# A change to a kernel

A Trainium2 kernel in raw Bass. Each change is traced through the code before it is run; then its result is given, and at the end why.

## The inputs

The reference program's inputs, by name, type and shape:

~~~text
L0_attn_x: float32 [1, 2048, 512]
L0_attn_W_qkv: float32 [512, 1536]
L0_attn_b_qkv: float32 [1536]
L0_attn_W_out: float32 [512, 512]
L0_attn_b_out: float32 [512]
L0_ffn_W1: float32 [2048, 512]
L0_ffn_W2: float32 [512, 2048]
L0_ffn_W3: float32 [2048, 512]
L0_c: float32 [1, 512]
L0_wmod: float32 [512, 3072]
L1_attn_Wq: float32 [512, 512]
L1_attn_bq: float32 [512]
L1_attn_Wk: float32 [512, 512]
L1_attn_bk: float32 [512]
L1_attn_Wv: float32 [512, 512]
L1_attn_bv: float32 [512]
L1_attn_Wo: float32 [512, 512]
L1_attn_bo: float32 [512]
L1_ffn_gate_w: float32 [1408, 512]
L1_ffn_up_w: float32 [1408, 512]
L1_ffn_down_w: float32 [512, 1408]
L1_ffn_gate_s: float32 [1408]
L1_ffn_up_s: float32 [1408]
L1_ffn_down_s: float32 [512]
L1_c: float32 [1, 512]
L1_wmod: float32 [512, 3072]
~~~

## The kernel

This version passes the check below. Parts that the changes do not touch are left out, as marked.

~~~python
from contextlib import ExitStack
import concourse.bass as bass
from concourse import mybir
F32 = mybir.dt.float32
F32R = mybir.dt.float32r
BF16 = mybir.dt.bfloat16
ALU = mybir.AluOpType
ACT = mybir.ActivationFunctionType
AX_X = mybir.AxisListType.X
P = 128
S = 2048
D = 512
# ... lines 13 to 15 left out
KT = D // P
T = S // P
NB = S // 512
# ... lines 19 to 26 left out
def build_program(nc, a, out):
    with ExitStack() as whole:
# ... lines 29 to 31 left out
        def sem(ctx, name):
            def give_back():
                nc.clear_and_free_semaphores(held.pop(id(ctx)))
                nc.all_engine_barrier()
            if id(ctx) not in held:
                held[id(ctx)] = []
                if ctx is not whole:
                    ctx.callback(give_back)
            held[id(ctx)].append(nc.alloc_semaphore(name))
            return held[id(ctx)][-1]
        def dram(name, shape, dt=F32):
            return nc.dram_tensor(name, shape, dt).ap()
        stored = sem(whole, "output_stored")
        banks = whole.enter_context(nc.psum_tensor("banks", [P, 8, 512], F32))
        bank = [banks[:, i, :] for i in range(8)]
        ident = sb(whole, "ident", [P, P])
        hadamard = sb(whole, "hadamard", [P, P], F32R)
        mod_cols = sb(whole, "mod_cols", [P, 2, 6, KT])
        tokens_a = sb(whole, "tokens_a", [P, T, D])
        early = sb(whole, "early_weights", [P, KT * D])
        early_loaded = sem(whole, "early_loaded")
# ... lines 53 to 59 stand in the diff
        w2_mixed = dram("w2_mixed", [H0, D])
        gates = dram("gates", [2 * 2, D])
        max_dram = dram("max_dram", [2, 2 * 4 * TB, P])
        def tile_rows(ap):
            return ap.rearrange("(t p) d -> p t d", p=P)
        def load_early_projection(sp, w, layer):
            sp.dma_start(early_square, tile_rows(w)).then_inc(early_loaded, 16)
            sp.dma_start(early_gate[:], gates[2 * layer:2 * layer + 1, :].broadcast_to([P, D])).then_inc(early_loaded, 16)
        def load_early_pair(sp, gate_w, up_w):
            for m, w in enumerate((gate_w, up_w)):
                sp.dma_start(early_pair[:, m, :, :], tile_rows(w)[:, :, 0:2 * P]).then_inc(early_loaded, 16)
        class Norm:
            def __init__(self, ctx, tag, src, shift, scale, ht_hi, ht_lo, used=None, zbufs=2, alloc=None, z=None, places=(0,) * NB, casts=False, z_of=None, h_of=None, ht_of=None):
                alloc = alloc or (lambda *what: sb(ctx, *what))
                self.used = used
                self.places, self.casts = places, casts
                self.src, self.shift, self.scale, self.ht = src, shift, scale, (ht_hi, ht_lo)
                self.stats = alloc(tag + "stats", [P, TB, 6])
                self.mv = alloc(tag + "mv", [P, 2, TB, 2])
                self.ve = alloc(tag + "ve", [P, 2, TB])
                self.std = alloc(tag + "std", [P, 2, TB])
# ... lines 81 to 86 left out
                self.ht_of = ht_of or (lambda b: [half[:, :, self.cols(b)] for half in self.ht])
# ... lines 88 to 99 left out
            def half_stats_vector(self, dve, b, half):
                for t in (2 * half, 2 * half + 1):
                    nc.vector.bn_stats(self.stats[:, t, :], self.src(b, t)).then_inc(self.stats_done, 1)
            def stats_vector(self, dve, b, halves=(0, 1)):
                q, base = b % 2, 10 * b
                for half in halves:
                    self.half_stats_vector(dve, b, half)
# ... lines 107 to 116 left out
            def z_vector(self, dve, b):
# ... lines 118 to 123 left out
                for t in range(TB):
                    nc.vector.tensor_scalar(self.z_of(b)[:, t, :], self.src(b, t), self.mv[:, q, t, 0:1],
                                            self.rstd[:, q, t:t + 1], ALU.subtract,
                                            ALU.mult).then_inc(self.z_ready, 1)
# ... lines 128 to 156 left out
            def split_vector(self, dve, b):
                for k in range(KT):
# ... lines 159 to 163 left out
                    nc.vector.tensor_tensor(self.ht_of(b)[1][:, k, :], self.h_of(b)[:, i % 2, :],
                                            self.ht_of(b)[0][:, k, :], ALU.subtract).then_inc(self.ht_ready, 1)
# ... lines 166 to 177 left out
            return mm
        def project_out(ctx, alloc, tag, next_w, bias, src, src_ready, res_ready, there, raw=early_square):
            gate = early_gate[:]
            w_hi = alloc(tag + "w_hi", [P, KT, D], F32R)
            w_lo = alloc(tag + "w_lo", [P, KT, D], F32R)
            c_hi = alloc(tag + "c_hi", [P, 2, G, 2 * P], F32R)
            c_lo = alloc(tag + "c_lo", [P, 2, G, 2 * P], F32R)
            bias_row = alloc(tag + "bias", [P, D])
            bias_loaded = sem(ctx, tag + "bias_loaded")
            gated = sem(ctx, tag + "w_gated_s")
            bias_gated = sem(ctx, tag + "bias_gated")
            w_hi_s = sem(ctx, tag + "w_hi_s")
            merged = sem(ctx, tag + "merged")
            w_ready = sem(ctx, tag + "w_ready")
            hi_s = sem(ctx, tag + "c_hi_s")
            c_ready = sem(ctx, tag + "c_ready")
            xb_ready = sem(ctx, tag + "xb_ready")
            proj = sem(ctx, tag + "proj")
            x_ready = sem(ctx, tag + "x_ready")
            class Parts:
                ready = x_ready
                parts_ready = c_ready
                multiplied = proj
                def sync(sp):
                    sp.dma_start(bias_row[:], bias.broadcast_to([P, D])).then_inc(bias_loaded, 16)
                def next_sync(sp):
                    sp.wait_ge(w_ready, KT)
                    load_early_pair(sp, *next_w)
                def weights_scalar(act):
                    for k in range(KT):
                        act.wait_ge(gated, k + 1)
                        nc.scalar.copy(w_hi[:, k, :], raw[:, k, :]).then_inc(w_hi_s, 1)
                def bias_vector(dve):
                    dve.wait_ge(bias_loaded, 16)
                    nc.vector.tensor_tensor(bias_row[:], bias_row[:], gate, ALU.mult).then_inc(bias_gated, 1)
                def merged_tensor(pe, k, left):
                    nc.tensor.matmul(bank[2 + k][:], left, raw[:, k, :], start=True, stop=True).then_inc(merged, 1)
                def merged_scalar(act):
                    for k in range(KT):
                        act.wait_ge(merged, k + 1)
                        nc.scalar.copy(w_hi[:, k, :], bank[2 + k][:]).then_inc(w_hi_s, 1)
                def merged_vector(dve, ks):
                    for k in ks:
                        dve.wait_ge(w_hi_s, k + 1)
                        nc.vector.tensor_tensor(w_lo[:, k, :], bank[2 + k][:], w_hi[:, k, :], ALU.subtract).then_inc(w_ready, 1)
                def weights_vector(dve):
                    def lo(k):
                        dve.wait_ge(w_hi_s, k + 1)
                        nc.vector.tensor_tensor(w_lo[:, k, :], raw[:, k, :], w_hi[:, k, :], ALU.subtract).then_inc(w_ready, 1)
                    dve.wait_ge(early_loaded, there)
                    for k in range(KT):
                        nc.vector.tensor_tensor(raw[:, k, :], raw[:, k, :], gate, ALU.mult).then_inc(gated, 1)
                        if k:
                            lo(k - 1)
                    lo(KT - 1)
                    dve.wait_ge(bias_loaded, 16)
                    nc.vector.tensor_tensor(bias_row[:], bias_row[:], gate, ALU.mult).then_inc(bias_gated, 1)
                def bias_gpsimd(pool):
                    pool.wait_ge(bias_gated, 1)
# ... lines 237 to 257 stand in the diff
                    src_ready(act, i // 2)
                    if i >= 2:
                        act.wait_ge(proj, 2 * (i - 1))
                    nc.scalar.copy(c_hi[:, i % 2, :, :], Parts.half(i)).then_inc(hi_s, 1)
                def lo_vector(dve, i):
                    dve.wait_ge(hi_s, i + 1)
                    nc.vector.tensor_tensor(c_lo[:, i % 2, :, :], Parts.half(i), c_hi[:, i % 2, :, :],
                                            ALU.subtract).then_inc(c_ready, 1)
                def tensor(pe, i):
                    pe.wait_ge(c_ready, i + 1)
                    for t in range(2):
                        n = 2 * i + t
                        if n >= 4:
                            pe.wait_ge(x_ready, n - 3)
                        c = slice(P * t, P * t + P)
                        for g in range(G):
                            if n == 0:
                                pe.wait_ge(w_ready, g + 1)
                            mm = product(bank[2 + n % 4][:], lambda _: (c_hi[:, i % 2, g, c], c_lo[:, i % 2, g, c]),
                                         lambda _: (w_hi[:, g, :], w_lo[:, g, :]), 1, first=(g == 0), last=(g == G - 1))
                        mm.then_inc(proj, 1)
# ... lines 279 to 283 left out
            return Parts
        def nothing(engine, b, part):
            pass
        def projection_and_norm(out_p, norm, ffn, more_tensor=nothing, more_vector=nothing, prepared=1, behind=None):
            def tensor(pe):
                for b in range(NB):
                    for part in range(2):
                        if b + 1 < NB:
                            more_tensor(pe, b + 1, part)
                        out_p.tensor(pe, 2 * b + part)
# ... lines 294 to 296 left out
            def scalar(act):
                if prepared > 1:
                    act.wait_ge(out_p.parts_ready, prepared)
                for b in range(NB):
                    if 2 * b + 1 >= prepared:
                        out_p.hi_scalar(act, 2 * b + 1)
                    if b:
                        norm.std_scalar(act, b - 1)
                    if b + 1 < NB:
                        out_p.hi_scalar(act, 2 * b + 2)
# ... lines 307 to 313 left out
            def statistics(dve, b):
                dve.wait_ge(out_p.ready, TB * (b + 1))
                norm.stats_vector(dve, b)
                norm.z_vector(dve, b)
            def vector(dve):
                for b in range(NB):
                    if 2 * b + 1 >= prepared:
                        out_p.lo_vector(dve, 2 * b + 1)
                    if b:
                        out_p.add_vector(dve, 2 * b - 1)
# ... lines 324 to 329 left out
                    out_p.add_vector(dve, 2 * b)
                    if b + 1 < NB:
                        out_p.lo_vector(dve, 2 * b + 2)
                        if b:
                            norm.split_vector(dve, b - 1)
                dve.wait_ge(out_p.ready, TB * NB - 2)
                norm.half_stats_vector(dve, NB - 1, 0)
                out_p.add_vector(dve, 2 * NB - 1)
                dve.wait_ge(out_p.ready, TB * NB)
                norm.stats_vector(dve, NB - 1, halves=(1,))
# ... lines 340 to 343 left out
        def feed_forward(ctx, alloc, first, tag, layer, there, gate_w, up_w, down_w, hidden, out_p, norm, used=None,
# ... lines 345 to 360 left out
            gate = tokens_b[:, 6656:6656 + D]
# ... lines 362 to 366 left out
            pieces = [half[:, :].rearrange("p (m k d) -> p m k d", m=4, k=KT) for half in (first, second)]
# ... lines 368 to 400 left out
            class Stage:
                upped, hidden_made, downed, added = up_mm, hid_s, down_mm, x_added
                units, blocks = ubase[-1], len(steps)
                def sync(sp):
                    sp.wait_ge(out_p.parts_ready, 2 * NB)
                    sp.dma_start(gate, gates[2 * layer + 1:2 * layer + 2, :].broadcast_to([P, D])).then_inc(gate_loaded, 16)
                    for s, seg in enumerate(segs):
# ... lines 408 to 414 left out
                        if s == 1 and next_w is not None:
                            sp.wait_ge(gu_ready, gu_before(1))
                            sp.dma_start(early_square, tile_rows(next_w)).then_inc(early_loaded, 16)
                        if s == 0 and not mixed:
                            sp.dma_start(gs[:], gate_s).then_inc(scales_loaded, 16)
                            sp.dma_start(us[:], up_s).then_inc(scales_loaded, 16)
                            sp.dma_start(drow, down_s.broadcast_to([P, D])).then_inc(scales_loaded, 16)
# ... lines 422 to 435 left out
                def tensor(pe, last_norm, behind):
# ... lines 437 to 446 left out
                    def up(k):
# ... lines 448 to 451 left out
                        for c in range(len(segs[s])):
# ... lines 453 to 455 left out
                            elif u == 1:
                                pe.wait_ge(out_p.ready, T - 2)
# ... lines 458 to 500 left out
                def first_weights_scalar(act):
                    act.wait_ge(early_loaded, there)
# ... lines 503 to 506 left out
                def first_weights_gpsimd(pool):
                    for piece, (m, ks) in enumerate(gu_pieces(0)):
                        pool.wait_ge(gu_hi, piece + 1)
                        nc.gpsimd.tensor_tensor(wl[m][0][:, ks, :], raws(0)[m][:, ks, :], wh[m][0][:, ks, :],
                                                ALU.subtract).then_inc(gu_ready, 1)
                def first_down_scalar(act):
                    act.wait_ge(out_p.multiplied, T)
# ... lines 514 to 564 left out
                def vector(dve, last_split, behind):
                    def down_halves(s):
                        if mixed:
                            dve.wait_ge(b_hi_s, s + 1)
                            nc.vector.tensor_tensor(dl[:, s % 2, :, :], raw_d, dh[:, s % 2, :, :], ALU.subtract).then_inc(b_ready, 1)
                        else:
                            dve.wait_ge(d_loaded, 16 * (s + 1))
                    def weights(s):
                        w = len(segs[s]) * P
                        for piece, (m, ks) in enumerate(gu_pieces(s)):
                            dve.wait_ge(gu_hi, gu_before(s) + piece + 1)
                            nc.vector.tensor_tensor(wl[m][s % 2][:, ks, 0:w], raws(s)[m][:, ks, 0:w],
                                                    wh[m][s % 2][:, ks, 0:w], ALU.subtract).then_inc(gu_ready, 1)
                        down_halves(s)
                    def down_weights(s, c):
# ... lines 580 to 585 left out
                        nc.vector.tensor_tensor(down[:, c, :], src, drow, ALU.mult).then_inc(down_s_, 1)
# ... lines 587 to 589 left out
                        nc.vector.tensor_tensor(dl[:, s % 2, c, :], down[:, c, :], dh[:, s % 2, c, :],
                                                ALU.subtract).then_inc(d_ready, 1)
                    def hidden_lo(k, c):
                        u = ubase[k] + c
                        dve.wait_ge(hh_s, u + 1)
                        nc.vector.tensor_tensor(hl[:, k % 2, c, :], act_[:, u % 2, :], hh[:, k % 2, c, :],
                                                ALU.subtract).then_inc(hl_s, 1)
# ... lines 597 to 607 left out
                    if mixed:
                        nc.vector.tensor_scalar(drow, gate, float(H0) ** -0.5, None, ALU.mult).then_inc(drow_ready, 1)
                    else:
                        dve.wait_ge(scales_loaded, 48)
                        nc.vector.tensor_tensor(drow, drow, gate, ALU.mult).then_inc(drow_ready, 1)
                    dve.wait_ge(drow_ready, 1)
                    late = None
                    for k, (s, b) in enumerate(steps):
# ... lines 616 to 622 left out
                        for c, ch in enumerate(segs[s]):
# ... lines 624 to 629 left out
                            if mixed:
                                nc.vector.tensor_tensor(act_[:, u % 2, :], up_bank, silu[:, u % 2, :],
                                                        ALU.mult).then_inc(hid_s, 1)
                            else:
                                nc.vector.scalar_tensor_tensor(out=act_[:, u % 2, :], in0=up_bank,
                                                               scalar=us[:, ch:ch + 1], in1=silu[:, u % 2, :],
                                                               op0=ALU.mult, op1=ALU.mult).then_inc(hid_s, 1)
# ... lines 637 to 657 left out
        def linear_projections(ctx, alloc, kv, k_sum, before):
            qt = tokens_b[:, :].rearrange("p (g t) -> p g t", g=G)
            ht = [[alloc(f"ht5_{part}{q}", [P, KT, 512], F32R) for part in ("hi", "lo")] for q in range(2)]
            w_hi = alloc("w5_hi", [P, 3, KT, D], F32R)
            w_lo = alloc("w5_lo", [P, 3, KT, D], F32R)
# ... lines 663 to 679 left out
            w_ready = sem(ctx, "w5_ready")
# ... lines 681 to 698 left out
            def load_decay(sp, b):
                sp.dma_start(decay_row[:], a["decay_row"][:, 512 * b:512 * b + 512].broadcast_to([P, 512])).then_inc(decay_loaded[b], 16)
            class Stage:
# ... lines 702 to 710 left out
                def first_scalar(act):
                    norm.h_scalar(act, 0)
                    act.wait_ge(early_loaded, QUERY1)
                    act.wait_ge(before.upped, before.units)
                    for k in range(KT):
                        nc.scalar.copy(w_hi[:, 0, k, :], w_raw[0][:, k, :]).then_inc(w_hi_ready, 1)
                def first_vector(dve):
                    norm.split_vector(dve, 0)
                def sync(sp):
                    sp.wait_ge(before.downed, TB * (before.blocks - NB))
                    sp.dma_start(bq[:], a["bq"]).then_inc(small_loaded, 16)
                    sp.dma_start(bk[:], a["bk"].broadcast_to([P, D])).then_inc(small_loaded, 16)
                    sp.dma_start(bv[:], a["bv"].broadcast_to([P, D])).then_inc(small_loaded, 16)
# ... lines 724 to 730 left out
                    sp.wait_ge(w_ready, KT)
# ... lines 732 to 735 left out
                def gpsimd(pool):
                    for k in range(KT):
                        pool.wait_ge(w_hi_ready, k + 1)
                        nc.gpsimd.tensor_tensor(w_lo[:, 0, k, :], w_raw[0][:, k, :], w_hi[:, 0, k, :],
                                                ALU.subtract).then_inc(w_ready, 1)
                    pool.wait_ge(early_loaded, OUT1)
                    for k in range(KT):
                        nc.gpsimd.tensor_tensor(early_square[:, k, :], early_square[:, k, :], early_gate[:], ALU.mult)
                def tensor(pe):
# ... lines 745 to 753 left out
                    def item(b, m):
# ... lines 755 to 761 left out
                        def chunk_ready(k):
                            pe.wait_ge(norm.ht_ready, KT * b + k + 1)
                            if b == 0:
                                pe.wait_ge(w_ready, k + 1)
                        dst = bank[2 + n % 4][:]
                        if m < G:
                            c = slice(P * m, P * m + P)
                            mm = product(dst, lambda k: (w_hi[:, 0, k, c], w_lo[:, 0, k, c]),
                                         lambda k: (norm.ht_of(b)[0][:, k, :], norm.ht_of(b)[1][:, k, :]), KT,
                                         before=chunk_ready if m == 0 else None)
                        else:
                            i = 1 + (m - G) % 2
                            if b == 0 and m < G + 2:
                                pe.wait_ge(w_ready, KT + i)
                            at = P * ((m - G) // 2)
                            c = slice(at, at + P)
                            mm = product(dst, lambda k: (norm.ht_of(b)[0][:, k, c], norm.ht_of(b)[1][:, k, c]),
                                         lambda k: (w_hi[:, i, k, :], w_lo[:, i, k, :]), KT)
# ... lines 780 to 786 left out
                def scalar(act):
# ... lines 788 to 802 left out
                    for i in (1, 2):
                        act.wait_ge(w_loaded[i], 16)
                        nc.scalar.copy(w_hi[:, i, :, :], w_raw[i]).then_inc(w_hi_ready, 1)
# ... lines 806 to 809 left out
                def vector(dve):
                    def weights(i):
                        dve.wait_ge(w_hi_ready, KT + i)
                        dve.wait_ge(w_ready, KT + i - 1)
                        nc.vector.tensor_tensor(w_lo[:, i, :, :], w_raw[i], w_hi[:, i, :, :],
                                                ALU.subtract).then_inc(w_ready, 1)
                    def item(b, m):
                        n = PER * b + m
                        if m < G:
# ... lines 819 to 821 left out
                            if b == 0 and m == 0:
                                dve.wait_ge(w_ready, KT + 2)
                            dve.wait_ge(q_relued, e + 1)
                            nc.vector.tensor_tensor(qt[:, m, 512 * b:512 * b + 512], q_relu[:, e % 2, :],
                                                    decay_row[:], ALU.mult).then_inc(read5, 1)
# ... lines 827 to 850 left out
                    for g in range(G):
                        src = bank[6 + g // 2][:, (g % 2) * kv_cols:(g % 2 + 1) * kv_cols]
                        nc.vector.tensor_tensor(kv[:, g, :], src[:, 0:P], bd_mask[:], ALU.mult)
                        nc.vector.tensor_scalar(k_sum[:, g, :], head_mask[:, g, :], src[:, P:P + 1], None, ALU.mult)
            return Stage
        kv_cols = P + 2
        with ExitStack() as ctx:
# ... lines 858 to 872 left out
            w_hi = sb(mem, "qkv_w_hi", [P, 3, KT, D], F32R)
            w_lo = sb(mem, "qkv_w_lo", [P, 3, KT, D], F32R)
# ... lines 875 to 905 left out
            w_ready = sem(ctx, "w_ready")
# ... lines 907 to 925 left out
            KB = 1024
# ... lines 927 to 934 left out
            qst = [place(f"qst{i}", [P, 4, 512], F32R, at * KB) for i, at in enumerate((0, 24, 40, 64))]
            kst = [place(f"kst{i}", [P, 4, 512], F32R, at * KB) for i, at in enumerate((8, 16, 32, 48, 56, 72, 80))]
            probs = place("probs", [P, PS, 4, 512], F32, 88 * KB)
            pairs_own = place("pairs_own", [P, 4, 512], F32, 120 * KB)
            pairs = [early_square, pairs_own]
            ones = place("ones", [P, HD], F32, 128 * KB)
            turned_rec = place("turned_rec", [P, TB * 4], F32, 128 * KB + 4 * HD)
# ... lines 942 to 944 left out
            NQ = G * NB
# ... lines 946 to 955 left out
            score_mm = sem(ctx, "score_mm")
# ... lines 957 to 965 left out
            def quads_before(n):
                g, j = divmod(n, NB)
                return g * (2 * NB * (NB + 1)) + 2 * j * (j + 1)
# ... lines 969 to 972 left out
            for n in range(NQ):
# ... lines 974 to 977 left out
            slots.append((NQ - 1, tiles_of(NQ - 1)))
            slot_at = {slot: at for at, slot in enumerate(slots)}
            turn_at = [slot_at[(n, tiles_of(n))] for n in range(NQ)]
# ... lines 981 to 985 left out
            QUADS = quads_before(NQ)
            def schedule():
                done, per_quad = PRELUDE, []
                goals = [(quads_before(n) - LEAD, turn_at[n] + 1) for n in range(1, NQ)]
                for q in range(QUADS):
                    free = max(n for n in range(NQ) if n < QS or quads_before(n - QS + 1) + AFTER_LOAD <= q)
                    limit = slot_at[(free + 1, 0)] if free + 1 < NQ else len(slots)
# ... lines 993 to 1004 left out
            quad_of_turn = [next((q for q in range(QUADS) if turn_at[n] in max_of_quad[q]), -1) for n in range(NQ)]
            steps = [(n, i) for n in range(NQ) for i in range(2 * (n % NB + 1))]
# ... lines 1007 to 1049 left out
            def max_vector(dve, slot):
# ... lines 1051 to 1053 left out
                if i == tiles_of(n):
# ... lines 1055 to 1059 left out
                    nc.vector.tensor_tensor(max_rows[:, 1, :], turned_max, max_rows[:, 0, :].bitcast(F32),
                                            ALU.subtract).then_inc(max_read, 1)
# ... lines 1062 to 1077 left out
            def qkv_sync(sp):
# ... lines 1079 to 1098 left out
                sp.dma_start(bias_v[:], a["v_bias"].broadcast_to([P, D])).then_inc(bias_loaded, 16)
# ... lines 1100 to 1106 left out
            def qkv_gpsimd(pool):
# ... lines 1108 to 1121 left out
                pool.dma_start(gates.rearrange("(one r) d -> one r d", one=1),
# ... lines 1123 to 1126 left out
            def qkv_tensor(pe):
# ... lines 1128 to 1155 left out
                def item(b, m):
# ... lines 1157 to 1162 left out
                    if b == 0 and m % G == 0 and m:
                        pe.wait_ge(w_ready, KT + m // G)
                    def chunk_ready(k):
                        pe.wait_ge(norm.ht_ready, KT * b + k + 1)
                        if b == 0:
                            pe.wait_ge(w_ready, k + 1)
# ... lines 1169 to 1171 left out
                    if m < 2 * G:
                        i, c = m // G, slice(P * (m % G), P * (m % G) + P)
                        mm = product(dst, lambda k: (w_hi[:, i, k, c], w_lo[:, i, k, c]),
                                     lambda k: (ht_hi[:, k, cols], ht_lo[:, k, cols]), KT,
                                     before=chunk_ready if m == 0 else None, behind=maxima)
                    else:
                        at = cols.start + P * (m - 2 * G)
                        c = slice(at, at + P)
                        mm = product(dst, lambda k: (ht_hi[:, k, c], ht_lo[:, k, c]),
                                     lambda k: (w_hi[:, 2, k, :], w_lo[:, 2, k, :]), KT, behind=maxima)
# ... lines 1182 to 1189 left out
            def qkv_scalar(act):
# ... lines 1191 to 1210 left out
                def weights(i):
                    if i == 0:
                        for k in range(KT):
                            act.wait_ge(w_chunk_loaded[k], 16)
                            nc.scalar.copy(w_hi[:, 0, k, :], w_raw[0][:, k, :]).then_inc(w_hi_ready, 1)
                        return
                    act.wait_ge(w_loaded[i], 16)
                    nc.scalar.copy(w_hi[:, i, :, :], w_raw[i]).then_inc(w_hi_ready, 1)
# ... lines 1219 to 1231 left out
            def qkv_vector(dve):
# ... lines 1233 to 1236 left out
                def take_sum(i):
# ... lines 1238 to 1248 left out
                    nc.vector.tensor_scalar(gate_sign, bank[7][:], 0.0, 2.0, ALU.is_ge, ALU.mult).then_inc(gate_step, 1)
                    nc.vector.tensor_scalar(gate_size[:], bank[7][:], -1.0, 0.25, ALU.mult, ALU.max).then_inc(gate_step, 1)
# ... lines 1251 to 1253 left out
                    nc.vector.scalar_tensor_tensor(out=gate_rows[:, l, int(vec == GB), :], in0=gate_sign,
                                                   scalar=-1.0, in1=gate_size[:], op0=ALU.add,
                                                   op1=ALU.mult).then_inc(gate_step, 1)
                    dve.wait_ge(gate_step, done + 4)
                    dve.sem_inc(mod_read, 1)
                def item(b, m):
# ... lines 1260 to 1263 left out
                    if m < 2 * G:
# ... lines 1265 to 1270 left out
                        nc.vector.scalar_tensor_tensor(out=out_lo[:, e % 2, :], in0=src,
                                                       scalar=bias_cols[:, m:m + 1], in1=out_hi[:, e % 2, :],
                                                       op0=ALU.add, op1=ALU.subtract).then_inc(qkv_out, 1)
# ... lines 1274 to 1284 left out
                def weights(i):
                    if i == 0:
                        for k in range(KT):
                            dve.wait_ge(w_hi_ready, k + 1)
                            nc.vector.tensor_tensor(w_lo[:, 0, k, :], w_raw[0][:, k, :], w_hi[:, 0, k, :],
                                                    ALU.subtract).then_inc(w_ready, 1)
                        return
                    dve.wait_ge(w_hi_ready, KT + i)
                    nc.vector.tensor_tensor(w_lo[:, i, :, :], w_raw[i], w_hi[:, i, :, :],
                                            ALU.subtract).then_inc(w_ready, 1)
                dve.wait_ge(csilu_ready, 1)
                nc.vector.tensor_copy(cwide[:], csilu[:].unsqueeze(3).broadcast_to([P, 2, KT, 32])).then_inc(cwide_ready, 1)
# ... lines 1297 to 1314 left out
            def attend_sync(sp):
                def load(n):
                    g, j = divmod(n, NB)
                    cols = slice(512 * j, 512 * j + 512)
                    if n >= QS:
                        sp.wait_ge(score_mm, 4 * quads_before(n - QS + 1))
# ... lines 1321 to 1331 left out
                    for part, (qs, ks) in enumerate(((q_hi, k_hi), (q_hi, k_lo), (q_lo, k_hi))):
                        rows = slice(HD * part, HD * part + HD)
                        sp.dma_start(qst[n % QS][rows, :, :].bitcast(F32),
                                     qs[g, :, cols].rearrange("(h d) t -> d h t", h=4)).then_inc(q_loaded[n % QS], 16)
                        sp.dma_start(kst[n % KS][rows, :, :].bitcast(F32),
                                     ks[g, :, cols].rearrange("(h d) t -> d h t", h=4)).then_inc(k_loaded[n % KS], 16)
                def rows_of_max(n):
                    sp.wait_ge(rows_ready, n + 1)
                    if n >= QS:
                        sp.wait_ge(score_mm, 4 * quads_before(n - QS + 1))
                    sp.dma_start(max_dram[n % 2].rearrange("(part ht) q -> ht part q", part=2),
                                 max_rows[:].bitcast(F32)).then_inc(rows_stored, 16)
                    sp.wait_ge(rows_stored, 16 * (n + 1))
                    sp.dma_start(qst[n % QS][BIASROW:BIASROW + 2, :, :].bitcast(F32),
                                 max_dram[n % 2].rearrange("(part h t) q -> part h (t q)", part=2, h=4)
                                 ).then_inc(max_stored[n % QS], 16)
                for n in range(3):
                    load(n)
                rows_of_max(0)
                load(3)
# ... lines 1352 to 1361 stand in the diff
                sp.dma_start(early_gate[:], gates[0:1, :].broadcast_to([P, D])).then_inc(early_loaded, 16)
                for b in range(NB):
                    rows = slice(TB * b, TB * b + TB)
                    sp.wait_ge(probs_read, quads_before(NQ - 1) + TB * (b + 1))
                    sp.dma_start(x[:, rows, :], tile_rows(a["L0_attn_x"])[:, rows, :]).then_inc(res_loaded[b], 16)
# ... lines 1367 to 1372 stand in the diff
                SLICES = D // FW
                def load_columns(c):
                    pool.dma_start(fw[c % 2], w2[:, :, FW * c:FW * c + FW]).then_inc(fw_loaded, 16)
                def butterfly(step):
                    c, r, odd = step // 8, step % 8 // 2, step % 2
                    if step % 8 == 0:
                        pool.wait_ge(fw_loaded, 16 * (c + 1))
                        if c:
                            pool.wait_ge(fw_stored, 16 * c)
                    elif odd == 0:
                        pool.wait_ge(fw_step, step)
                    half = 1 << r
                    src = fw[(c + r) % 2].rearrange("p (a b h) d -> p a b (h d)", b=2, h=half)
                    dst = fw[(c + r + 1) % 2].rearrange("p (a b h) d -> p a b (h d)", b=2, h=half)
                    nc.gpsimd.tensor_tensor(dst[:, :, odd, :], src[:, :, 0, :], src[:, :, 1, :],
                                            ALU.subtract if odd else ALU.add).then_inc(fw_step, 1)
                    if step % 8 == 7:
                        pool.wait_ge(fw_step, step + 1)
                        pool.dma_start(w2m[:, :, FW * c:FW * c + FW], fw[c % 2]).then_inc(fw_stored, 16)
                        if c + 1 < SLICES:
                            load_columns(c + 1)
                def add_pair(s):
                    o, c0 = pair_index[s], pair_column(s)
                    if o >= 2:
                        pool.wait_ge(pairs_used, o - 1)
                    for h in range(4):
                        pool.wait_ge(exp_done, 4 * (2 * s + 1) + h + 1)
                        nc.gpsimd.tensor_tensor(pairs[o % 2][:, h, c0:512], probs[:, 2 * s % PS, h, c0:512],
                                                probs[:, (2 * s + 1) % PS, h, c0:512], ALU.add).then_inc(pair_ready, 1)
                pool.wait_ge(qkv_done, PER * NB)
                pool.wait_ge(qkv_out, PER * NB)
                nc.gpsimd.memset(ones[:], 1.0).then_inc(ones_ready, 1)
                for i in range(2, KS):
                    pool.wait_ge(ones_ready, i + 1)
                    nc.gpsimd.memset(kst[i][BIASROW:BIASROW + 2, :, :].bitcast(F32), 1.0).then_inc(ones_ready, 1)
                pool.wait_ge(ones_ready, KS + 1)
                mixed_at = {n: c for c, n in enumerate((0, 1, 2, 4, 5, 6, 8, 9))}
                load_columns(0)
                for s, (n, i) in enumerate(steps):
                    if s in pair_index:
                        add_pair(s)
# ... lines 1414 to 1419 stand in the diff
                    return P * max(kt - TB * (n % NB), 0)
                def score(s, half, h):
                    n, i = steps[s]
                    g, j = divmod(n, NB)
                    kt = 2 * i + half
                    sh = 4 * (2 * s + half) + h
                    if i == half == h == 0:
                        pe.wait_ge(max_stored[n % QS], 16 * (n // QS + 1))
                        pe.wait_ge(ones_ready, n + 1 if n < 2 else KS + 1)
                    t = kt - TB * j
                    c0 = min(first_column(n, kt), 2 * P)
                    dst = score_bank(sh)
                    if WIDE_FROM + 3 <= sh < WIDE_FROM + 6:
                        pe.wait_ge(max_read, len(slots))
                    elif sh >= WIDE_FROM + 6:
                        pe.wait_ge(exp_done, sh - 5)
                    elif sh >= 3:
                        pe.wait_ge(exp_done, sh - 2)
                    else:
                        pe.wait_ge(qkv_out, PER * NB - 2 + sh)
# ... lines 1440 to 1446 left out
                    mm.then_inc(score_mm, 1)
                def phase(s, half):
                    tiles = max_of_quad[2 * s + half]
                    for h in range(4):
                        score(s, half, h)
# ... lines 1452 to 1461 left out
                def context(s):
# ... lines 1463 to 1472 left out
                    for half in range(2):
                        q, kt = 2 * s + half, 2 * i + half
                        c0 = first_column(n, kt)
                        pe.wait_ge(exp_done, 4 * q + 4)
                        for h in range(4):
                            at = HD * (4 * g + h)
                            mm = nc.tensor.matmul(bank[6][HD * h:HD * h + HD, c0:512], v[:, kt, at:at + HD],
                                                  probs[:, q % PS, h, c0:512], start=(kt == 0),
                                                  stop=(last and half == 1))
                        if paired:
                            if diagonal and half == 0:
# ... lines 1484 to 1489 left out
                    for half in range(2):
                        q, kt = 2 * s + half, 2 * i + half
# ... lines 1492 to 1511 left out
            def attend_scalar(act):
                for s, (n, i) in enumerate(steps):
                    for half in range(2):
                        q = 2 * s + half
                        c0 = P * max(2 * i + half - TB * (n % NB), 0)
                        for h in range(4):
                            sh = 4 * q + h
                            act.wait_ge(score_mm, sh + 1)
# ... lines 1520 to 1525 left out
            def attend_vector(dve):
                def final_tile(n):
                    return pairs_own[:, 0, :] if n == NQ - 1 else early_gate[:]
                def finalize(n, part):
                    g, j = divmod(n, NB)
                    tile = final_tile(n)
                    if part == 0:
                        dve.wait_ge(probs_read, quads_before(n + 1))
                        dve.wait_ge(pairs_used, pair_index[steps.index((n, 2 * j + 1))] + 1)
                        nc.vector.transpose(tile, bank[7][:]).then_inc(fin_step, 1)
                    elif part == 1:
                        dve.wait_ge(fin_step, 3 * n + 1)
                        nc.vector.reciprocal(turned_rec[:], tile.rearrange("p (b a) -> p b a", a=32)[:, :, 0]).then_inc(fin_step, 1)
                    elif part == 2:
                        dve.wait_ge(fin_step, 3 * n + 2)
                        nc.vector.transpose(tile, turned_rec[:].unsqueeze(2).broadcast_to([P, 4 * TB, 32])).then_inc(fin_step, 1)
                    else:
                        dve.wait_ge(fin_step, 3 * n + 3)
                        if n == 3 * NB:
                            dve.wait_ge(fw_stored, 16 * (D // FW))
                        nc.vector.tensor_tensor(ctx0[:, g, 512 * j:512 * j + 512], bank[6][:], tile,
                                                ALU.mult).then_inc(ctx_done, 1)
                for s, (n, i) in enumerate(steps):
                    for slot in max_of_quad[2 * s]:
                        max_vector(dve, slot)
                    tiles = max_of_quad[2 * s + 1]
                    for part in range(4):
                        if n and i == 0:
# ... lines 1554 to 1570 stand in the diff
                                ctx0, lambda engine, b: engine.wait_ge(ctx_done, NQ - NB + 1 + b),
                                lambda pool, t: pool.wait_ge(res_loaded[t // TB], 16), OUT0, raw0)
            norm2 = Norm(ctx, "n2_", lambda b, t: x[:, TB * b + t, :], mod_cols[:, 0, SB, :],
                         mod_cols[:, 0, CB, :], h2_hi, h2_lo, zbufs=1, alloc=alloc, places=(0, 0, 6, 4), casts=True)
            forward = feed_forward(ctx, alloc, alloc("f0_w_first", [P, 4 * KT * 2 * P], F32R), "f0_", 0, FFN0,
                                   a["w1t"], a["w3t"], w2_mixed, H0, out_p, norm2, next_w=a["w_qkv1"][0])
            both.close()
            layer1 = ExitStack()
            kv = sb(layer1, "kv", [P, G, P])
            k_sum = sb(layer1, "k_sum", [P, G, 32])
            third_map = {"ht5_hi0": 8, "ht5_lo0": 16, "ht5_hi1": 32, "ht5_lo1": 40, "w5_hi": 64, "w5_lo": 88, "w5_raw1": 112,
                         "n3_z": 112, "w5_raw2": 120, "bk": 48, "bv": 50, "decay_row": 56, "bd_mask": 58, "head_mask": 58.5,
                         "decay_col": 59, "bq": 59.25, "q_relu": 0, "k_biased": 4, "v_tile": 24, "k_tile": 52, "n3_h": 60,
                         "n3_stats": 128.5, "n3_mv": 128.625, "n3_ve": 128.75, "n3_std": 128.875, "n3_rstd": 129}
            linear = linear_projections(ctx, lambda name, shape, dt=F32: place(name, shape, dt, int(third_map[name] * KB)),
                                        kv, k_sum, forward)
            on_tensor, on_scalar, on_vector = projection_and_norm(out_p, norm2, forward, prepared=2, behind=linear)
            with nc.Block() as block:
                @block.sync
                def _(sp):
                    qkv_sync(sp)
# ... lines 1592 to 1594 left out
                def _(pool):
                    qkv_gpsimd(pool)
                    attend_gpsimd(pool)
                    out_p.bias_gpsimd(pool)
# ... lines 1599 to 1618 left out
        with layer1 as ffn:
# ... lines 1620 to 1623 left out
            with ExitStack() as ctx:
# ... lines 1625 to 1635 left out
                with ExitStack() as mem:
                    def alloc(name, shape, dt=F32):
                        return sb(mem, name, shape, dt)
                    out_p = project_out(ctx, alloc, "o1_", (a["gate_wt"], a["up_wt"]), a["b_out1"],
                                        at, lambda act, b: act.wait_ge(at_ready, G * (b + 1)),
                                        lambda pool, t: None, OUT1)
# ... lines 1642 to 1644 left out
                forward = feed_forward(ctx, lambda *what: sb(ffn, *what), first_w, "f1_", 1, FFN1, a["gate_wt"], a["up_wt"], a["down_wt"], H1,
                                       out_p, norm, lambda act: act.wait_ge(zb_mm, G * NB),
# ... lines 1647 to 1659 left out
                def attend(dve, i):
# ... lines 1661 to 1663 left out
                    nc.vector.tensor_tensor(here, zb_bank(i), here, ALU.mult).then_inc(at_ready, 1)
# ... lines 1665 to 1669 left out
                on_tensor, on_scalar, on_vector = projection_and_norm(out_p, norm, forward,
                                                                      in_two_parts(zb_step), in_two_parts(attend))
                with nc.Block() as block:
                    @block.sync
                    def _(sp):
                        out_p.sync(sp)
                        sp.dma_start(pattern, a["spread"][:, 0:G * P]).then_inc(spread_loaded, 16)
                        sp.dma_start(of_block[:], a["spread"][:, G * P:G * P + NB]).then_inc(spread_loaded, 16)
                        out_p.next_sync(sp)
                        forward.sync(sp)
                    @block.gpsimd
                    def _(pool):
                        pool.wait_ge(spread_loaded, 32)
                        for b in range(NB):
                            nc.gpsimd.tensor_scalar(spread[:, b, :], pattern, of_block[:, b:b + 1], None,
                                                    ALU.mult).then_inc(spread_ready, 1)
                        out_p.bias_gpsimd(pool)
                        forward.first_weights_gpsimd(pool)
                    @block.tensor
                    def _(pe):
# ... lines 1690 to 1698 left out
                        for g in range(G):
                            if g == 0:
                                pe.wait_ge(kv_copied, 1)
                            out_p.merged_tensor(pe, g, kv_t[:, P * g:P * g + P])
# ... lines 1703 to 1706 left out
                    def _(act):
                        act.wait_ge(kv_turned, 1)
                        nc.scalar.copy(kv_t, bank[6][:]).then_inc(kv_copied, 1)
                        out_p.merged_scalar(act)
                        out_p.hi_scalar(act, 0)
                        on_scalar(act)
                    @block.vector
                    def _(dve):
                        out_p.bias_vector(dve)
# ... lines 1716 to 1722 left out
                        nc.vector.tensor_tensor(z_lo[:], z_sum, z_hi[:], ALU.subtract).then_inc(z_step, 1)
                        out_p.merged_vector(dve, range(0, 1))
                        for i in range(G):
                            attend(dve, i)
                        out_p.merged_vector(dve, range(1, KT))
                        out_p.lo_vector(dve, 0)
# ... lines 1729 to 1751 left out
def kernel(**inputs):
# ... lines 1753 to 1759 left out
    row = lambda m: np.asarray(m).reshape(1, -1)
    arrays = {
# ... lines 1762 to 1764 left out
        "v_bias": row(b[:, 2]),
        "w_out0": inputs["L0_attn_W_out"], "b_out0": row(inputs["L0_attn_b_out"]),
# ... lines 1767 to 1770 left out
        "bq": flat(inputs["L1_attn_bq"]), "bk": row(inputs["L1_attn_bk"]), "bv": row(inputs["L1_attn_bv"]),
        "w_out1": np.asarray(inputs["L1_attn_Wo"]).T, "b_out1": row(inputs["L1_attn_bo"]),
# ... lines 1773 to 1775 left out
        "down_s": row(inputs["L1_ffn_down_s"]),
# ... lines 1777 to 1788 left out
~~~

## The check

Each version is built for the chip and then run in the instruction-level simulator with its race detector on. The run must end, and the outputs must be finite and agree with the reference within bounds. A version can fail by a data race, a semaphore race, a deadlock, NaN or inf, wrong values, a read of memory that it has not written, or a refusal by the build. The simulator fills memory that was never written with NaN and refuses most reads of bytes that still belong to an earlier tile.

## Change 1, to the kernel above

~~~diff
--- before.py
+++ after.py
@@ -53,7 +53,7 @@
         early_square = early[:].rearrange("p (k d) -> p k d", k=KT)
         early_pair = early[:].rearrange("p (m k d) -> p m k d", m=2, k=KT)
         early_gate = sb(whole, "early_gate", [P, D])
-        OUT0, FFN0, QUERY1, OUT1, FFN1 = 32, 64, 80, 112, 144
+        OUT0, FFN0, QUERY1, OUT1, FFN1 = 48, 80, 96, 128, 160
         x = tokens_a
         SA, CA, GA, SB, CB, GB = range(6)
         q_hi, q_lo, k_hi, k_lo = (dram(n, [G, P, S]) for n in ("q_hi", "q_lo", "k_hi", "k_lo"))
@@ -237,21 +237,30 @@
                     for t in range(T):
                         res_ready(pool, t)
                         nc.gpsimd.tensor_tensor(x[:, t, :], x[:, t, :], bias_row[:], ALU.add).then_inc(xb_ready, 1)
-                def prepare_vector(dve, halves):
+                def gate_gpsimd(pool, k, row):
+                    if k == 0:
+                        pool.wait_ge(early_loaded, there - 16)
+                    nc.gpsimd.tensor_tensor(raw[:, k, :], raw[:, k, :], row, ALU.mult).then_inc(gated, 1)
+                def weight_hi_vector(dve, k):
+                    dve.wait_ge(gated, k + 1)
+                    nc.vector.tensor_copy(w_hi[:, k, :], raw[:, k, :]).then_inc(w_hi_s, 1)
+                def weight_lo_gpsimd(pool, k):
+                    pool.wait_ge(w_hi_s, k + 1)
+                    if k == 0:
+                        pool.wait_ge(gated, KT)
+                    nc.gpsimd.tensor_tensor(w_lo[:, k, :], raw[:, k, :], w_hi[:, k, :], ALU.subtract).then_inc(w_ready, 1)
+                def context_hi_vector(dve, i):
+                    src_ready(dve, i // 2)
+                    nc.vector.tensor_copy(c_hi[:, i % 2, :, :], Parts.half(i)).then_inc(hi_s, 1)
+                def context_lo_gpsimd(pool, i):
+                    pool.wait_ge(hi_s, i + 1)
+                    nc.gpsimd.tensor_tensor(c_lo[:, i % 2, :, :], Parts.half(i), c_hi[:, i % 2, :, :],
+                                            ALU.subtract).then_inc(c_ready, 1)
+                def rest_vector(dve):
                     dve.wait_ge(early_loaded, there)
-                    for k in range(KT):
-                        nc.vector.tensor_tensor(raw[:, k, :], raw[:, k, :], gate, ALU.mult).then_inc(gated, 1)
-                    for k in range(KT):
-                        dve.wait_ge(gated, k + 1)
-                        nc.vector.tensor_copy(w_hi[:, k, :], raw[:, k, :]).then_inc(w_hi_s, 1)
-                    for k in range(KT):
-                        dve.wait_ge(w_hi_s, k + 1)
-                        nc.vector.tensor_tensor(w_lo[:, k, :], raw[:, k, :], w_hi[:, k, :], ALU.subtract).then_inc(w_ready, 1)
-                    for i in range(halves):
-                        src_ready(dve, i // 2)
-                        nc.vector.tensor_copy(c_hi[:, i % 2, :, :], Parts.half(i)).then_inc(hi_s, 1)
-                        Parts.lo_vector(dve, i)
                     Parts.bias_vector(dve)
+                    dve.wait_ge(c_ready, 1)
+                    Parts.lo_vector(dve, 1)
                 def half(i):
                     return src[:, :, 2 * P * i:2 * P * i + 2 * P]
                 def hi_scalar(act, i):
@@ -1352,10 +1361,10 @@
                 loads = [(quads_before(n - QS + 1), 1, n) for n in range(QS, NQ)]
                 turns = [(quad_of_turn[n], 0, n) for n in range(1, NQ)]
                 for at, is_load, n in sorted(loads + turns):
-                    if n == NQ - 1 and not is_load:
-                        sp.wait_ge(score_mm, 4 * quads_before(NQ - NB))
+                    (load if is_load else rows_of_max)(n)
+                    if n == NQ - 1 and is_load:
                         sp.dma_start(raw0, tile_rows(a["w_out0"])).then_inc(early_loaded, 16)
-                    (load if is_load else rows_of_max)(n)
+                        sp.dma_start(gate_row, gates[0:1, :].broadcast_to([P, D])).then_inc(early_loaded, 16)
                 sp.wait_ge(score_mm, 4 * quads_before(NQ - 1))
                 out_p.sync(sp)
                 sp.wait_ge(ctx_done, NQ - 1)
@@ -1367,6 +1376,11 @@
                 sp.wait_ge(pairs_used, len(pair_index))
                 out_p.next_sync(sp)
                 forward.sync(sp)
+            GATED = {(12, 1): (0, 1), (13, 2): (2, 3)}
+            WEIGHT_HI = {(13, 1): (0,), (13, 2): (1,), (14, 0): (2, 3)}
+            WEIGHT_LO = {(13, 3): (0, 1), (14, 0): (2,), (14, 1): (3,)}
+            CONTEXT_HI = {(14, 1): (0,), (14, 3): (1,)}
+            CONTEXT_LO = {(14, 2): (0,)}
             def attend_gpsimd(pool):
                 w2 = a["w2t"].rearrange("(c p) d -> p c d", p=P)
                 w2m = w2_mixed.rearrange("(c p) d -> p c d", p=P)
@@ -1414,6 +1428,12 @@
                     if not off_diagonal(s) and n in mixed_at:
                         for step in range(0, 3) if i == 2 * (n % NB) else range(3, 8):
                             butterfly(8 * mixed_at[n] + step)
+                    for k in GATED.get((n, i), ()):
+                        out_p.gate_gpsimd(pool, k, gate_row)
+                    for k in WEIGHT_LO.get((n, i), ()):
+                        out_p.weight_lo_gpsimd(pool, k)
+                    for half in CONTEXT_LO.get((n, i), ()):
+                        out_p.context_lo_gpsimd(pool, half)
                 pool.wait_ge(fw_stored, 16 * (D // FW))
             def attend_tensor(pe):
                 def first_column(n, kt):
@@ -1554,17 +1574,22 @@
                             finalize(n - 1, part)
                         for slot in tiles[len(tiles) * part // 4:len(tiles) * (part + 1) // 4]:
                             max_vector(dve, slot)
-                out_p.prepare_vector(dve, 2)
+                    for k in WEIGHT_HI.get((n, i), ()):
+                        out_p.weight_hi_vector(dve, k)
+                    for half in CONTEXT_HI.get((n, i), ()):
+                        out_p.context_hi_vector(dve, half)
+                out_p.rest_vector(dve)
                 for part in range(4):
                     finalize(NQ - 1, part)
             second_map = {"o0_c_hi": 0, "f0_hid_hi": 0, "f0_w_first": 8 * KB, "o0_c_lo": 24 * KB, "f0_hid_lo": 24 * KB,
                           "o0_raw": 32 * KB, "n2_z": 32 * KB, "f0_w_second": 32 * KB, "o0_bias": 40 * KB, "n2_h": 42 * KB,
                           "n2_stats": 46 * KB, "n2_mv": 46 * KB + 96, "n2_ve": 46 * KB + 160, "n2_std": 46 * KB + 192,
-                          "n2_rstd": 46 * KB + 224, "o0_w_hi": 48 * KB, "f0_d_hi": 48 * KB, "o0_w_lo": 56 * KB,
+                          "n2_rstd": 46 * KB + 224, "o0_w_hi": 48 * KB, "f0_d_hi": 48 * KB, "o0_w_lo": 56 * KB, "o0_gate": 56 * KB,
                           "f0_d_lo": 56 * KB, "h2_hi": 64 * KB, "h2_lo": 96 * KB}
             def alloc(name, shape, dt=F32):
                 return place(name, shape, dt, second_map[name])
             res_loaded = [sem(ctx, f"res_loaded{b}") for b in range(NB)]
+            gate_row = alloc("o0_gate", [P, D])[:]
             raw0 = alloc("o0_raw", [P, KT * D])[:].rearrange("p (k d) -> p k d", k=KT)
             h2_hi, h2_lo = (alloc(n, [P, KT, S], F32R) for n in ("h2_hi", "h2_lo"))
             out_p = project_out(ctx, alloc, "o0_", (a["w1t"], a["w3t"]), a["b_out0"],
~~~

### Trace

1. Inventory of the diff, in order.
 - Constants: `OUT0, FFN0, QUERY1, OUT1, FFN1` each rise by 16; these are thresholds on `early_loaded`.
 - `project_out`: `prepare_vector` goes. `gate_gpsimd`, `weight_hi_vector`, `weight_lo_gpsimd`, `context_hi_vector`, `context_lo_gpsimd` and `rest_vector` come, on `gated`, `w_hi_s`, `w_ready`, `hi_s`, `c_ready`.
 - `attend_sync`: the `raw0` load moves behind `load(15)`, and a `gate_row` load joins it, both on `early_loaded`.
 - The tables `GATED` to `CONTEXT_LO` place pieces at steps (12,1) to (14,3).
 - The gpsimd and vector loops call them.
 - `second_map` adds `o0_gate` at 56 KB, the start of `o0_w_lo`; `gate_row` is [128, 512].

2. Counts on `early_loaded`. raw0 gives 16, gate_row 32, early_gate 48 = `OUT0`. Two pair loads give 80 = `FFN0`, the next square 96, a projection with its gate 128, a pair 160. `there - 16` is 32, which covers raw0 and gate_row. The totals agree.

3. Is the memory under raw0 and gate_row free? raw0 spans 32 to 40 KB, which is `kst[2]` (n = 2, 9). gate_row spans 56 to 58 KB, inside `kst[4]` (n = 4, 11). `load(15)` waits `score_mm` for 4 * quads_before(12) = 480, so all scores with n below 12 are done. The loads follow that wait on the same queue. No later n uses either slot, so the bytes are free.

4. Overlap of gate_row with `w_lo[:, 0, :]`. The gate is read by four Pool multiplies; `weight_lo_gpsimd` for k = 0 has `pool.wait_ge(gated, KT)`, which is 4. The Trainium skill says consecutive Pool instructions are no barrier between cores, and this wait gives completion. The overlap is closed there.

5. Destinations of the moved work. `w_hi` at 48 KB is `kst[3]` (n = 3, 10), finished by 480 and ordered through `gated`. `c_hi` at 0 is `qst[0]`, last n = 12. At (14,1) Vector has run `finalize(12)` at (13,0), with `probs_read` at quads_before(13), and `src_ready` waits `ctx_done` 13. `c_lo` at 24 KB is `qst[1]`, last n = 13. Pool writes it at (14,2) after `hi_s` 1, which Vector gives after `finalize(13)` at (14,0). The score reads are therefore behind every write.

6. Deadlock between Pool and Vector? Pool (12,1) needs the two DMAs, behind scores up to quad 119; those need only earlier Pool work. Vector (13,1) needs `gated` 1 and (13,2) needs 2, from Pool (12,1). Pool (13,3) needs `gated` 4, given at Pool (13,2), and `w_hi_s` 2. Vector (14,0) needs `gated` 4. Pool (14,0) needs `w_hi_s` 3 from the end of Vector (14,0), whose `finalize(13)` needs `add_pair` (13,3), done earlier on Pool. Pool (14,2) needs `hi_s` 1 from Vector (14,1). No printed cycle exists. Lines 1452 to 1511 are partly omitted.

7. Mixed incrementers. `c_ready` gets 1 from Pool, then Vector waits `c_ready` 1 before `lo_vector(1)` makes it 2. `hi_s` gets 1 and 2 from Vector; Scalar adds 3 only after `parts_ready` 2 (`prepared=2`). `w_hi_s` is Vector only, `w_ready` Pool only. These four are ordered.

8. Operand legality. The new Pool operands, raw0, gate_row, w_hi, w_lo, ctx0, c_hi, c_lo, are all SBUF tensors; none is in PSUM. Pool subtraction into F32R already occurs in `first_weights_gpsimd`. Space does not grow, since gate_row lies inside w_lo. Whether the store of `gates` is complete before the earlier read rests on omitted lines 1123 to 1126.

9. Pool's wait at 32: can early_gate's increments meet it? That DMA follows `sp.wait_ge(ctx_done, NQ - 1)`, so `finalize(14)`, so `add_pair` (14,5), which stands after Pool's (12,1) wait in program order. It is ordered.

10. Vector's wait at 48 in `rest_vector`: can other increments meet it? The next users of `early_loaded` are the two pair loads in `next_sync`, behind `sp.wait_ge(w_ready, KT)`. In the removed `prepare_vector`, `w_ready` 4 came after `dve.wait_ge(early_loaded, there)`, so the pair loads could not start until the wait was over. Now `w_ready` reaches 4 on Pool at (14,1), before early_gate is even issued. The removed block's ordering goes with it.

11. Does another wait restore it? On the sync queue after early_gate come `probs_read` up to 144 + 16 = 160, then `pairs_used` at its full count, then `next_sync`. Both are met by work on the Tensor engine from scores, exps and pair sums. `rest_vector` stands after all Vector steps; nothing in n = 15's printed contexts waits on it. `ctx_done` 15 comes from (15,0), before it. No printed wait tells the sync queue that early_gate landed or that Vector passed 48.

12. Effect. With raw0 and gate_row at 32, early_gate may have given say 10 of its 16, while the pair loads give 6: the value is 48, and `bias_vector` reads `early_gate[:]` with shares missing. The Trainium skill says completion on an HWDGE queue is not FIFO, and warns that two DMAs in flight on one semaphore can meet a wait early. Being issued first does not close this. In usual timing early_gate lands long before quad 160, so values would probably be right, but the ordering is absent.

13. Later thresholds: `first_weights_scalar` waits 80, the sum of everything issued until then; the next square waits for `gu_ready`, which follows that wait. They stay sound.

14. Weighing. Memory reuse, counts and the step tables hold as far as printed. The one open fault is the wait for 48 on `early_loaded`, which increments of early_gate or of the pair loads can meet, since `w_ready` no longer implies that wait. The unordered read of early_gate is its consequence. The forecast is a semaphore race; the doubt is whether the detector counts loads on one queue as ordered.

Verdict before the run: it fails with a semaphore race (chance of passing: 17 in 100).

### Result

The version failed with a semaphore race.

~~~text
SemaphoreRace: SP (I-363) increments semaphore 101:early_loaded from 48 to 64 and is not ordered after DVE (I-15599)'s wait for it >= 48, which can be met by SP (I-352) (incremented it to 48) and also by this update: on hardware the wait may pass after either.
~~~

## Trying a fix

Steps 10 and 11 found this: I-352 is the `early_gate` load (to 48), I-363 the first pair load (to 64), I-15599 the wait in `rest_vector`. `attend_sync` has to wait for the counted 48 before `next_sync`; that orders both pair loads and leaves the moved work in place.

~~~diff
--- before.py
+++ after.py
@@ -1375,4 +1375,5 @@
                     sp.dma_start(x[:, rows, :], tile_rows(a["L0_attn_x"])[:, rows, :]).then_inc(res_loaded[b], 16)
                 sp.wait_ge(pairs_used, len(pair_index))
+                sp.wait_ge(early_loaded, OUT0)
                 out_p.next_sync(sp)
                 forward.sync(sp)
~~~

An increment ordered after the increments that a wait counted cannot meet that wait early. With SP itself waiting for 48, both pair loads follow all shares of `raw0`, `gate_row` and `early_gate`. Those loads are issued earlier on the same queue, so the wait adds no cycle, and no count or space changes. The remaining risk is a second fault in the moved work or in omitted lines; the printed orderings of `c_ready`, `hi_s` and `w_ready` hold. Chance of passing: 85 in 100.

The patched version passed the check.

The run confirms that a wait by the sync queue for the count at `OUT0` removes the race, with Pool and Vector still doing the moved pieces; it was not run on a chip. This cures the fault: the pair loads cannot start until raw0, gate_row and early_gate have landed. It gives up only an overlap of those loads with early_gate still in flight. The wait for 48 on the sync queue was not the only possible cure: ordering the pair loads after Vector's own wait would also satisfy the rule. No other printed place shows the same slip.

## Why change 1 failed

For a wait for at least a count, a later increment is safe if it is ordered after the wait, or after the increments that the wait counted. Before the change `w_ready` gave the first order, since Vector raised it after its own wait in `prepare_vector`.

On a chip, the Trainium skill's DMA page says two DMAs in flight on one semaphore can fill each other's count. The wait could then pass with part of early_gate still stale for the bias multiply. That is possible rather than certain, as early_gate is issued much earlier; not run.

The trace in hindsight. Steps 10 and 11 decided it, and step 11 already names the two orders that were missing: that early_gate has landed, or that Vector has passed its wait. The patched version supplies the first. The numbers of steps 3 and 11 recount: 4 * quads_before(12) = 4 * 120 = 480, and quads_before(15) = 144, plus 16 is 160.

The result settles the doubt in step 14: issue on one queue did not count as order. The omitted lines around the store of `gates` (step 8) and among lines 1452 to 1511 (step 6) remain unread, but the patched version passes with the same schedule, so neither fails this check.

To carry over. When work is moved or reordered, list for each later increment of a shared counting semaphore what orders it after each earlier threshold's wait, or after the increments that this wait counted, and check that one of the two orders still holds. If neither does, order the later increment after that wait or after the increments that the wait counted.
